# A change to a kernel

A Trainium2 kernel in Tile. Each change is traced through the code before it is run; then its result is given, and at the end why.

## The inputs

From the reference program:

~~~python
kernel_name = 'mk_adaln_d1_jaxref_r4_9b2dc8'
~~~

The reference program's inputs, by name, type and shape:

~~~text
L0_attn_x: float32 [4, 512, 512]
L0_attn_ln1_g: float32 [512]
L0_attn_ln1_b: float32 [512]
L0_attn_ln2_g: float32 [512]
L0_attn_ln2_b: float32 [512]
L0_attn_tm_decay: float32 [512]
L0_attn_tm_first: float32 [512]
L0_attn_tm_mk: float32 [1, 1, 512]
L0_attn_tm_mv: float32 [1, 1, 512]
L0_attn_tm_mr: float32 [1, 1, 512]
L0_attn_Wk: float32 [512, 512]
L0_attn_Wv: float32 [512, 512]
L0_attn_Wr: float32 [512, 512]
L0_attn_Wo: float32 [512, 512]
L0_attn_cm_mk: float32 [1, 1, 512]
L0_attn_cm_mr: float32 [1, 1, 512]
L0_attn_Wkey: float32 [2048, 512]
L0_attn_Wval: float32 [512, 2048]
L0_attn_Wcr: float32 [512, 512]
L0_ffn_Wsh_up: float32 [2, 512, 256]
L0_ffn_Wsh_down: float32 [2, 256, 512]
L0_ffn_Wrt_up: float32 [16, 512, 256]
L0_ffn_Wrt_down: float32 [16, 256, 512]
L0_ffn_W_router: float32 [512, 16]
L0_c: float32 [4, 512]
L0_wmod: float32 [512, 3072]
~~~

## The kernel

This version passes the check below. Parts that the changes do not touch are left out, as marked.

~~~python
from contextlib import ExitStack
import concourse.bass as bass
import concourse.tile as tile
from concourse import mybir
from concourse.masks import make_identity
from concourse._compat import with_exitstack
F32 = mybir.dt.float32
I32 = mybir.dt.int32
AF = mybir.ActivationFunctionType
ALU = mybir.AluOpType
AX = mybir.AxisListType
P = 128
B, T, H = 4, 512, 512
NT = T // P
NK = H // P
FF = 4 * H
NF = FF // P
NG = FF // H
D = 256
ND = D // P
E_SH, E_RT = 2, 16
TOP = 2
N = B * T
NTT = B * NT
N_SLOT = (TOP * N - E_RT) // P + E_RT
ROWS = N_SLOT * P
N_FIRST = 41
N_SURE = TOP * (B - 1) * T // P
EPS = 1e-5
N_ROW_TILES = 64
N_WARM = 6
AHEAD = 3
NEG = -1e38
(LN1_G, LN1_B, LN2_G, LN2_B, FIRST, MK, MV, MR, CK, CR) = range(10)
(SA, CA, GA, SB, CB, GB) = range(6)
@with_exitstack
def adaln_block(
    ctx: ExitStack,
    tc: tile.TileContext,
    x: bass.AP,
    c_t: bass.AP,
    w_mod: bass.AP,
    vecs: bass.AP,
    wk_t: bass.AP,
    wv_t: bass.AP,
    wr_t: bass.AP,
    wo_t: bass.AP,
    wkey_t: bass.AP,
    wval_t: bass.AP,
    wcr_t: bass.AP,
    sh_up: bass.AP,
    sh_down: bass.AP,
    rt_up: bass.AP,
    rt_down: bass.AP,
    w_router: bass.AP,
    out: bass.AP,
):
    tc_guard = tc.manual_schedule(engines={getattr(mybir.EngineType, e) for e in ("PE", "DVE", "Activation", "Pool", "SP")})
    ctx.enter_context(tc_guard)
    nc = tc.nc
    SMALL = dict(allow_small_or_imprecise_dtypes=True)
    const = ctx.enter_context(tc.tile_pool(name="const", bufs=1))
    wpool = ctx.enter_context(tc.tile_pool(name="w", bufs=8))
    tpool = ctx.enter_context(tc.tile_pool(name="t", bufs=N_ROW_TILES))
    stat = ctx.enter_context(tc.tile_pool(name="stat", bufs=8))
    dram = ctx.enter_context(tc.tile_pool(name="dram", bufs=1, space=bass.MemoryType.DRAM))
    psum = ctx.enter_context(tc.tile_pool(name="psum", bufs=4, space=bass.MemoryType.PSUM))
    def bank(name, tag="ps"):
        return psum.tile([P, 512], F32, tag=tag, name=name)
    def row_tile(name, shape=(P, H)):
        return tpool.tile(list(shape), F32, tag="t", name=name)
    def w_tile(name):
        return wpool.tile([P, NK, H], F32, tag="w", name=name)
    def load_w(src, name, parts=1):
        w = w_tile(name)
        n = NK // parts
        rows = src.rearrange("(k p) o -> p k o", p=P)
        for i in range(parts):
            nc.sync.dma_start(w[:, i * n : (i + 1) * n, :], rows[:, i * n : (i + 1) * n, :])
        return w
    def load_mod(i, parts=1):
        return load_w(w_mod[:, i * H : (i + 1) * H], f"wmod_{i}", parts)
    def load_x(b, t, name):
        xt = row_tile(name)
        nc.sync.dma_start(xt, x[b, t * P : (t + 1) * P, :])
        return xt
    cs = const.tile([P, NK, B], F32, tag="cs", name="cs")
    nc.sync.dma_start(cs, c_t)
    vec = const.tile([P, 10, NK], F32, tag="vec", name="vec")
    nc.sync.dma_start(vec, vecs)
    x1s = [None] * B
    x1s[0] = [load_x(0, t, f"x_0_{t}") for t in range(NT)]
    wm = {CA: load_mod(CA, parts=4), SA: load_mod(SA, parts=4)}
    wk, wv = load_w(wk_t, "wk"), load_w(wv_t, "wv")
    x1s[1] = [load_x(1, t, f"x_1_{t}") for t in range(NT)]
    wr, wo = load_w(wr_t, "wr"), load_w(wo_t, "wo")
    ident = const.tile([P, P], F32, tag="ident", name="ident")
    make_identity(nc, ident)
    minus_half = const.tile([P, 1], F32, tag="mhalf", name="minus_half")
    nc.gpsimd.memset(minus_half, -0.5)
    ones = const.tile([P, H], F32, tag="ones", name="ones")
    nc.gpsimd.memset(ones, 1.0)
    cs_wide = const.tile([P, NK, 32], F32, tag="cs_wide", name="cs_wide")
    nc.gpsimd.memset(cs_wide, 0.0)
    csig = const.tile([P, NK, B], F32, tag="csig", name="csig")
    nc.scalar.activation(csig, cs, AF.Sigmoid)
    nc.vector.tensor_mul(cs, cs, csig)
    nc.vector.tensor_copy(cs_wide[:, :, :B], cs)
    warm = bank("ps_warm", "acc")
    for i in range(N_WARM):
        nc.tensor.matmul(warm, ident, ones, start=(i == 0), stop=(i == N_WARM - 1))
    mod_d = dram.tile([6, B, H], F32, tag="mod", name="mod_d")
    def mod_products(rows):
        ps = bank(f"ps_mod_{rows[0]}", "acc")
        for k in range(NK):
            for j, i in enumerate(rows):
                nc.tensor.matmul(
                    ps[32 * j : 32 * (j + 1), :],
                    cs_wide[:, k, :],
                    wm[i][:, k, :],
                    start=(k == 0),
                    stop=(k == NK - 1),
                    tile_position=(0, 32 * j),
                )
        return ps
    def mod_rows(rows, ps):
        row = row_tile(f"row_{rows[0]}")
        n_gates = sum(i in (GA, GB) for i in rows)
        if n_gates:
            at = slice(0, 32 * n_gates)
            mag = row_tile(f"mag_{rows[0]}")
            nc.scalar.activation(mag[at, :], ps[at, :], AF.Abs, scale=2.0)
            nc.vector.tensor_scalar(row[at, :], ps[at, :], 0.0, 0.5, ALU.is_ge, ALU.subtract)
            nc.vector.scalar_tensor_tensor(row[at, :], mag[at, :], 0.5, row[at, :], ALU.max, ALU.mult)
        for j, i in enumerate(rows):
            at = slice(32 * j, 32 * j + B)
            if i in (CA, CB):
                nc.scalar.activation(row[at, :], ps[at, :], AF.Identity, bias=ones[at, 0:1])
            elif i in (SA, SB):
                nc.scalar.activation(row[at, :], ps[at, :], AF.Copy)
            nc.sync.dma_start(mod_d[i], row[at, :])
    def spread(i, b):
        t = row_tile(f"mod_{i}_{b}")
        nc.sync.dma_start(t, mod_d[i, b : b + 1, :].broadcast_to([P, H]))
        return t
    def spread_first(i):
        ps = bank(f"ps_first_{i}", "ps")
        if i == CA:
            nc.tensor.matmul(ps, ones[0:1, :P], ones[0:1, :], start=True, stop=False)
        for k in range(NK):
            nc.tensor.matmul(
                ps, cs[:, k, 0:1].broadcast_to([P, P]), wm[i][:, k, :], start=(k == 0 and i != CA), stop=(k == NK - 1)
            )
        return ps
    def statistics(src, name):
        st = stat.tile([P, 6], F32, tag="st", name=f"st_{name}")
        nc.vector.bn_stats(st, src)
        mv = stat.tile([P, 2], F32, tag="mv", name=f"mv_{name}")
        nc.vector.bn_aggr(mv, st)
        rstd = stat.tile([P, 1], F32, tag="rstd", name=f"rstd_{name}")
        nc.vector.tensor_scalar(rstd, mv[:, 1:2], EPS, None, ALU.add)
        nc.gpsimd.tensor_tensor(rstd, rstd, minus_half, ALU.pow)
        return mv, rstd
    def modulated(dst, src, s, gain, bias):
        mv, rstd = s
        nc.vector.scalar_tensor_tensor(dst, src, mv[:, 0:1], gain, ALU.subtract, ALU.mult)
        nc.vector.scalar_tensor_tensor(dst, dst, rstd, bias, ALU.mult, ALU.add)
    def shift_of(s, name):
        mv, rstd = s
        nm = stat.tile([P, 1], F32, tag="nm", name=f"nm_{name}")
        nc.vector.scalar_tensor_tensor(nm, mv[:, 0:1], -1.0, rstd, ALU.mult, ALU.mult)
        return nm
    def normed(src, s, name):
        mv, rstd = s
        nm = shift_of(s, name)
        n = row_tile(f"xn_{name}")
        nc.scalar.activation(n, src, AF.Identity, scale=rstd, bias=nm)
        return n
    def turned(xn, k, name, tag):
        ps = bank(f"ps_t_{name}_{k}", tag)
        for t in range(NT):
            nc.tensor.transpose(ps[:, t * P : (t + 1) * P], xn[t][:, k * P : (k + 1) * P], ident)
        return ps
    def affine(ps, k, gain, bias, name):
        hT = row_tile(f"hT_{name}_{k}", (P, T))
        nc.scalar.activation(hT, ps, AF.Identity, scale=vec[:, gain, k : k + 1], bias=vec[:, bias, k : k + 1])
        return hT
    def mixed(hT, k, m, name, late=None):
        t = row_tile(f"mix_{name}_{m}_{k}", (P, T))
        nc.scalar.activation(t, hT, AF.Copy, scale=vec[:, m, k : k + 1])
        if m == MR:
            u = row_tile(f"shift_{name}_{m}_{k}", (P, T))
            nc.scalar.activation(u, hT, AF.Copy, scale=inv[:, m - MK, k : k + 1])
            nc.gpsimd.tensor_add(t[:, 1:], t[:, 1:], u[:, : T - 1])
        else:
            def shifted():
                nc.vector.scalar_tensor_tensor(
                    t[:, 1:], hT[:, : T - 1], inv[:, m - MK, k : k + 1], t[:, 1:], ALU.mult, ALU.add
                )
            shifted() if late is None else late.append(shifted)
        return t
    time_mixes, channel_mixes = [None] * B, [None] * B
    gate_sums = {}
    spreads = {}
    early = {}
    def time_loads(b):
        if x1s[b] is None:
            x1s[b] = [load_x(b, t, f"x_{b}_{t}") for t in range(NT)]
        spreads[b] = spread(CA, b), spread(SA, b)
    def mix_steps(xn, gain, bias, mixes, out, name, tag):
        ps = turned(xn, 0, name, tag)
        late = []
        yield
        for k in range(NK):
            ready, late = late, []
            nc.scalar.activation(
                ps, ps, AF.Identity, scale=vec[:, gain, k : k + 1], bias=vec[:, bias, k : k + 1]
            )
            for m in mixes:
                out[m].append(mixed(ps, k, m, name, late))
            if k + 1 < NK:
                ps = turned(xn, k + 1, name, tag)
            for shifted in ready:
                shifted()
            yield
        for shifted in late:
            shifted()
    def time_front(b):
        xt = x1s[b]
        ca, sa = spreads.pop(b)
        s0, s1, xn = {}, {}, {}
        def a(t):
            s0[t] = early[b][t] if b in early else statistics(xt[t], f"ln0_{b}_{t}")
        def m(t):
            modulated(xt[t], xt[t], s0[t], ca, sa)
            s1[t] = statistics(xt[t], f"ln1_{b}_{t}")
        def n(t):
            xn[t] = normed(xt[t], s1[t], f"ln1_{b}_{t}")
# ... lines 239 to 254 left out
        yield from mix_steps(xn, LN1_G, LN1_B, (MK, MV, MR), time_mixes[b], f"ln1_{b}", "acc")
    def channel_front(b, tag):
        xt = x1s[b]
        s, xn = {}, {}
        for half in (0, 2, 4):
            for t in (half, half + 1):
                if t < NT:
                    s[t] = statistics(xt[t], f"ln2_{b}_{t}")
                if t >= 2:
                    xn[t - 2] = normed(xt[t - 2], s[t - 2], f"ln2_{b}_{t - 2}")
            yield
        channel_mixes[b] = {i: [] for i in (CK, CR)}
        yield from mix_steps(xn, LN2_G, LN2_B, (CK, CR), channel_mixes[b], f"ln2_{b}", tag)
# ... lines 268 to 285 left out
    def project(w, acts, m, ps):
        for k in range(NK):
            nc.tensor.matmul(ps, w[:, k, m * P : (m + 1) * P], acts[k], start=(k == 0), stop=(k == NK - 1))
    def project_tokens(w, acts, t, ps):
        for k in range(NK):
            nc.tensor.matmul(ps, acts[k][:, t * P : (t + 1) * P], w[:, k, :], start=(k == 0), stop=(k == NK - 1))
    rws = [None] * B
    pend = []
    def flush():
        while pend:
            pend.pop(0)()
    def exponents(b, m, ps_k):
        p, e1, e2 = (row_tile(f"{n}_{b}_{m}", (P, T)) for n in ("p", "e1", "e2"))
        nc.scalar.activation(e2, ps_k, AF.Relu, scale=-1.0, bias=over[:, 1, m : m + 1])
        nc.scalar.activation(e1, ps_k, AF.Relu, bias=over[:, 0, m : m + 1])
        nc.scalar.activation(e2, e2, AF.Exp, scale=-1.0)
        nc.scalar.activation(e1, e1, AF.Exp, scale=-1.0)
        nc.scalar.activation(e1, e1, AF.Copy, scale=0.0)
        return p, e1, e2
    def fraction(b, m, ps_v, p, e1, e2):
        av = row_tile(f"av_{b}_{m}", (P, T))
        nc.gpsimd.tensor_add(p, e1, e2)
        nc.vector.tensor_mul(av, e2, ps_v)
        nc.gpsimd.tensor_add(av, av, e1)
        return p, av
    def gated(b, m, ps_r, p, e2):
        er = row_tile(f"er_{b}_{m}", (P, T))
        nc.scalar.activation(er, ps_r, AF.Exp, scale=-1.0)
        def divide():
            nc.vector.scalar_tensor_tensor(p, er, 1.0, p, ALU.add, ALU.mult)
            nc.vector.reciprocal(p, p)
            nc.gpsimd.tensor_mul(e2, e2, p)
        pend.append(divide)
        rws[b].append(e2)
    def k_step(b, m):
        ps = bank(f"ps_k_{b}_{m}")
        project(wk, time_mixes[b][MK], m, ps)
        yield
        out = exponents(b, m, ps)
        flush()
        return out
    def v_step(b, m, st, tag="ps"):
        ps = bank(f"ps_v_{b}_{m}", tag)
        project(wv, time_mixes[b][MV], m, ps)
        yield
        out = fraction(b, m, ps, *st)
        flush()
        return out
    def r_step(b, m, st):
        ps = bank(f"ps_r_{b}_{m}")
        project(wr, time_mixes[b][MR], m, ps)
        yield
        gated(b, m, ps, *st)
    def o_steps(b):
        flush()
        for t in range(NT):
            ps = bank(f"ps_o_{b}_{t}", "acc")
            project_tokens(wo, rws[b], t, ps)
            nc.vector.tensor_add(x1s[b][t], x1s[b][t], ps)
            yield
        rws[b] = None
    def time_first():
# ... lines 348 to 370 left out
        for k in range(NK):
            hTs.append(affine(turns[k], k, LN1_G, LN1_B, f"ln1_{b}"))
            mx[MK].append(mixed(hTs[k], k, MK, f"ln1_{b}"))
            for m in range(NK):
                nc.tensor.matmul(
                    kps[m], wk[:, k, m * P : (m + 1) * P], mx[MK][k], start=(k == 0), stop=(k == NK - 1)
                )
        for m in (MV, MR):
            for k in range(NK):
                mx[m].append(mixed(hTs[k], k, m, f"ln1_{b}"))
        yield
        sts = [exponents(b, m, kps[m]) for m in range(2)]
        for m in range(NK):
            st = yield from v_step(b, m, sts[m], "acc")
            if m + 2 < NK:
                sts.append(exponents(b, m + 2, kps[m + 2]))
            yield from r_step(b, m, st)
            if m == 0:
# ... lines 389 to 393 left out
        ps = mod_products(rows)
# ... lines 395 to 397 left out
    def time_mix(b):
        rws[b] = []
        if 1 < b < B - 1:
            time_loads(b + 1)
        for m in range(NK):
            st = yield from k_step(b, m)
            st = yield from v_step(b, m, st)
            yield from r_step(b, m, st)
            if m == 0 and b > 1:
                yield from o_steps(b - 1)
        time_mixes[b] = None
    h3_d = dram.tile([N, H], F32, tag="h3_d", name="h3_d")
    h3s = [None] * B
    HT, NF2 = T // 2, NF // 2
    N_PAIR = NF2 // 2
    (A11, S2, S1, A12, S3, S4, A22) = range(7)
    keys_d = dram.tile([N_PAIR, P, 7 * H], F32, tag="keys_d", name="keys_d")
    keys = {}
    def load_keys(b, p):
        lo = wpool.tile([P, 4, H], F32, tag="w", name=f"keys_{b}_{p}_lo")
        hi = wpool.tile([P, 4, H], F32, tag="w", name=f"keys_{b}_{p}_hi")
        blocks = [lo[:, i, :] for i in range(4)] + [hi[:, i, :] for i in range(3)]
        keys[b, p] = [t.rearrange("p (k f) -> p k f", k=NK // 2) for t in blocks]
        if b == 0:
            for i, f, h in ((A11, 0, 0), (A12, 0, 1), (S3, 1, 0), (A22, 1, 1)):
                at = f * (FF // 2) + p * HT
                rows = wkey_t[h * HT : (h + 1) * HT, at : at + HT]
                nc.sync.dma_start(keys[b, p][i], rows.rearrange("(k p) f -> p k f", p=P))
        else:
            nc.sync.dma_start(lo, keys_d[p, :, : 4 * H].rearrange("p (i o) -> p i o", i=4))
            nc.sync.dma_start(hi[:, :3, :], keys_d[p, :, 4 * H :].rearrange("p (i o) -> p i o", i=3))
        return lo, hi
    loaded = {}
    def key_sums(p):
        k = keys[0, p]
        nc.vector.tensor_add(k[S1], k[S3], k[A22])
        nc.vector.tensor_sub(k[S2], k[S1], k[A11])
        nc.vector.tensor_sub(k[S3], k[A11], k[S3])
        nc.vector.tensor_sub(k[S4], k[A12], k[S2])
    def keep_keys(p):
        lo, hi = loaded.pop(p)
        nc.sync.dma_start(keys_d[p, :, : 4 * H].rearrange("p (i o) -> p i o", i=4), lo)
        nc.sync.dma_start(keys_d[p, :, 4 * H :].rearrange("p (i o) -> p i o", i=3), hi[:, :3, :])
    (Q11, Q12, Q21, Q22, T1, T2, T3, T4) = range(8)
    sums_d = dram.tile([4, P, NF2 * HT], F32, tag="sums_d", name="sums_d")
    quarters = {}
    def load_quarter(b, q):
        w = wpool.tile([P, NF2, HT], F32, tag="w", name=f"wval_{b}_{q}")
        if q >= T1:
            nc.sync.dma_start(w, sums_d[q - T1].rearrange("p (k o) -> p k o", k=NF2))
        else:
            i, j = divmod(q, 2)
            rows = wval_t[i * (FF // 2) : (i + 1) * (FF // 2), j * HT : (j + 1) * HT]
            nc.sync.dma_start(w, rows.rearrange("(k p) o -> p k o", p=P))
        return w
    def value_sums():
        def load(n):
            t = [row_tile(f"wsum_{n}_{q}", (P, 2, HT)) for q in range(4)]
            for q in range(4):
                i, j = divmod(q, 2)
                at = i * (FF // 2) + n * 2 * P
                rows = wval_t[at : at + 2 * P, j * HT : (j + 1) * HT]
                nc.sync.dma_start(t[q], rows.rearrange("(k p) o -> p k o", p=P))
            return t
        def store(n, t):
            at = slice(n * 2 * HT, (n + 1) * 2 * HT)
            for i, q in ((T1, Q11), (T3, Q12), (T2, Q22), (T4, Q21)):
                nc.sync.dma_start(sums_d[i - T1, :, at].rearrange("p (k o) -> p k o", k=2), t[q])
# ... lines 466 to 468 left out
        for n in range(N_PAIR):
            t = ahead.pop(0)
            nc.vector.tensor_sub(t[Q11], t[Q12], t[Q11])
            nc.vector.tensor_sub(t[Q12], t[Q22], t[Q12])
# ... lines 473 to 477 left out
            if n + 2 < N_PAIR:
                ahead.append(load(n + 2))
            yield
        store(*done)
    def front_and_sums():
# ... lines 483 to 491 left out
        t = wpool.tile([P, 4, NK // 2, HT], F32, tag="w", name="wcr_sums")
# ... lines 493 to 498 left out
    def channel_mix(b):
        xk, xr = channel_mixes[b][CK], channel_mixes[b][CR]
        x1, ga = x1s[b], gas.pop(b)
        B11, B12, B21, B22 = [
            [xk[i * NK // 2 + k][:, j * HT : (j + 1) * HT] for k in range(NK // 2)] for i in range(2) for j in range(2)
        ]
        terms = {}
        def key_terms(n):
            name, one, other = (("T1", B12, B11), ("T3", B22, B12), ("T2", B22, "T1"), ("T4", B21, "T2"))[n]
            t = row_tile(f"{name}_{b}", (P, NK // 2, HT))
            terms[name] = [t[:, k, :] for k in range(NK // 2)]
            for k in range(NK // 2):
                nc.vector.tensor_sub(terms[name][k], one[k], terms.get(other, other)[k] if isinstance(other, str) else other[k])
        def copied(name, ps):
            t = row_tile(f"{name}_{b}")
            nc.scalar.activation(t, ps, AF.Copy)
            return t
        def gate_product(ps, acts, w, fresh):
            for k in range(NK // 2):
                for j in range(2):
                    nc.tensor.matmul(
                        ps[:, j * HT : (j + 1) * HT],
                        acts[k][:, j * P : (j + 1) * P],
                        w[:, k, :],
                        start=(fresh and k == 0 and j == 0),
                        stop=(k == NK // 2 - 1 and j == 1),
                        skip_group_check=True,
                    )
        def gate_block(i, j):
            return wcr[:, i * NK // 2 : (i + 1) * NK // 2, j * HT : (j + 1) * HT]
        srs = {}
        def gate(i, j, v, out):
            nc.scalar.activation(out, v, AF.Sigmoid)
            both = out.rearrange("p (t o) -> p t o", t=2)
            row = ga[:, None, j * HT : (j + 1) * HT].broadcast_to([P, 2, HT])
            nc.gpsimd.tensor_tensor(both, both, row, ALU.mult)
            srs[i, j] = out
        flush()
        left = gate_sums.pop(b)
        xres = [load_x(b, t, f"xr_{b}_{t}") for t in range(NT)]
        X = bank(f"ps_gx_{b}", "acc")
        gate_product(X, left["A11"], gate_block(0, 0), True)
        g1 = copied("g1", X)
        Y = bank(f"ps_gy_{b}", "acc")
# ... lines 543 to 546 left out
        Z = bank(f"ps_gz_{b}", "acc")
# ... lines 548 to 565 left out
        def late():
            gate_product(Y, left["A22"], wct["T4"], False)
            nc.vector.tensor_add(g1, g1, Y)
            gate(1, 0, g1, g1)
        order_of = (Q11, T2, T1, Q21, T3, Q22, T4)
        def get(n):
            if n < len(order_of) and (b, order_of[n]) not in quarters:
                quarters[b, order_of[n]] = load_quarter(b, order_of[n])
        a11, a12, a21, a22 = ([None] * N_PAIR for _ in range(4))
        def key_product(ps, w, acts, fresh):
            for c in range(2):
                for k in range(NK // 2):
                    nc.tensor.matmul(
                        ps[:, c * HT : (c + 1) * HT],
                        w[:, k, c * P : (c + 1) * P],
                        acts[k],
                        start=(fresh and c == 0 and k == 0),
                        stop=(c == 1 and k == NK // 2 - 1),
                        skip_group_check=True,
                    )
        def silu(v, name, engine):
            s = row_tile(f"{name}_{b}")
            nc.scalar.activation(s, v, AF.Sigmoid)
            engine.tensor_mul(s, s, v)
            return s.rearrange("p (c t) -> p c t", c=2)
        def last_product(p, k, Y, c1):
            def do():
                key_product(Y, k[A22], terms["T4"], False)
                nc.vector.tensor_add(c1, c1, Y)
                a12[p] = silu(c1, f"a12_{p}", nc.vector)
                nc.vector.tensor_add(a21[p], a21[p], a22[p])
            return do
        for p in range(N_PAIR):
            k = keys.pop((b, p))
            X = bank(f"ps_kx_{b}_{p}", "acc")
            key_product(X, k[A11], B11, True)
            c1 = copied(f"kc1_{p}", X)
            late()
            if p + 1 < N_PAIR:
                loaded[p + 1] = load_keys(b, p + 1)
            else:
                get(0), get(1)
            Y = bank(f"ps_ky_{b}_{p}", "acc")
# ... lines 609 to 612 left out
            Z = bank(f"ps_kz_{b}_{p}", "acc")
# ... lines 614 to 633 left out
        def product(q, acts, ps, fresh, done=None, mid=None):
            w = quarters.pop((b, q))
            for half in range(2):
                pairs = range(half * N_PAIR // 2, (half + 1) * N_PAIR // 2)
# ... lines 638 to 655 left out
        def minus(dst, one, other):
            return lambda p: nc.vector.tensor_sub(dst[p], one[p], other[p])
        def result(i, j, part):
            sr = srs[i, j]
            nc.vector.tensor_mul(sr, sr, part)
            for t in range(2):
                x = x1[2 * i + t][:, j * HT : (j + 1) * HT]
                nc.vector.tensor_add(x, x, sr[:, t * HT : (t + 1) * HT])
        X = bank(f"ps_x_{b}", "acc")
# ... lines 665 to 667 left out
        Y = bank(f"ps_y_{b}", "acc")
# ... lines 669 to 672 left out
        Z = bank(f"ps_z_{b}", "acc")
# ... lines 674 to 694 left out
    def slots_by(b):
        return (TOP * (b + 1) * T - E_RT) // P + E_RT
    gates = const.tile([P, TOP, NTT], F32, tag="gates", name="gates")
    picks = [const.tile([P, NTT, E_RT], F32, tag=f"pick_{i}", name=f"pick_{i}") for i in range(TOP)]
    sums = const.tile([P, NTT + 1, E_RT], F32, tag="sums", name="sums")
    begun = const.tile([P, B + 1, E_RT], F32, tag="begun", name="begun")
    base = const.tile([P, B + 1], F32, tag="base", name="base")
    off_last = const.tile([P, E_RT], F32, tag="off_last", name="off_last")
    pos_i = const.tile([P, TOP, NTT], I32, tag="pos_i", name="pos_i")
    token_sum = const.tile([N_SLOT, P], F32, tag="token_sum", name="token_sum")
    token = const.tile([P, N_SLOT], I32, tag="token", name="token")
    behind = const.tile([1, N_SLOT], F32, tag="behind", name="behind")
    expert = [const.tile([1, n], I32, tag=f"expert_{n}", name=f"expert_{n}") for n in (N_SURE, N_SLOT)]
    used = const.tile([1, 1], I32, tag="used", name="used")
    def small(name, n, dtype=F32):
        return stat.tile([P, n], dtype, tag=name, name=name, bufs=1)
    def table(name, n=NT):
        return stat.tile([P, n, E_RT], F32, tag=name, name=name, bufs=1)
    def channel_back(b):
# ... lines 714 to 717 left out
        def pause(n):
            for _ in range(n if last else 0):
                yield
        def m(t):
            xn[t] = row_tile(f"h3r_{b}_{t}")
            modulated(xn[t], xt[t], s[t], cb, sb)
        def store(t):
            nc.sync.dma_start(h3_d[(b * NT + t) * P : (b * NT + t + 1) * P, :], xn[t])
        h3s[b] = []
        def chunk(k, ps):
            h = row_tile(f"h3_{b}_{k}", (P, T))
            if last and k % 2:
                nc.vector.tensor_copy(h, ps)
            else:
                nc.scalar.activation(h, ps, AF.Copy)
            h3s[b].append(h)
        for t in range(NT):
            s[t] = statistics(xt[t], f"ln3_{b}_{t}")
# ... lines 736 to 745 left out
        if last:
# ... lines 747 to 754 left out
            yield
        else:
            for half in (0, 2):
                pss = [turned(xn, k, f"ln3_{b}", "ps") for k in (half, half + 1)]
# ... lines 759 to 762 left out
        ps = bank(f"ps_l_{b}")
# ... lines 764 to 776 left out
        tiles = slice(b * NT, (b + 1) * NT)
        def widened(t):
            return t[:, :, None].broadcast_to(wide)
        def each(t):
            return t[:, None, :].broadcast_to(wide)
# ... lines 782 to 811 left out
        W = NT * E_RT
# ... lines 813 to 833 left out
        if b == 0:
            nc.vector.scalar_tensor_tensor(place, each(off), float(P), place, ALU.mult, ALU.add)
            nc.vector.tensor_copy(off_last, off)
        else:
            step, ge = small("step", E_RT), table("ge")
            nc.vector.tensor_sub(step, off, off_last)
# ... lines 840 to 845 left out
        pos = stat.tile([P, TOP, NT], F32, tag="pos", name=f"pos_{b}", bufs=1)
# ... lines 847 to 849 left out
        part = stat.tile([P, TOP, NT], I32, tag="part", name=f"part_{b}", bufs=1)
        slot_of, row_of = (stat.tile([P, TOP, NT], F32, tag=n, name=f"{n}_{b}", bufs=1) for n in ("slot_of", "row_of"))
# ... lines 852 to 876 left out
        if last:
# ... lines 878 to 887 left out
            yield
        else:
            ps = bank(f"ps_rows_{b}")
            for i in range(TOP):
# ... lines 892 to 900 left out
            if b == 0:
                nc.vector.tensor_copy(token_sum, ps[:N_SLOT, :P])
            else:
                nc.vector.tensor_add(token_sum, ps[:N_SLOT, :P], token_sum)
        nc.vector.tensor_scalar(ends[0:1, :], ends[0:1, :], base[0:1, b : b + 1], None, ALU.add)
        half = N_SLOT // 2 + 1
        tab, count = row_tile(f"behind_{b}", (1, half, E_RT)), row_tile(f"count_{b}", (1, N_SLOT))
        for lo in (0, half):
# ... lines 909 to 915 left out
            )
            nc.vector.tensor_reduce((count if b else behind)[:, lo:hi], tab[:, : hi - lo], AX.X, ALU.add)
        if b:
            nc.vector.tensor_add(behind, behind, count)
# ... lines 920 to 925 left out
        else:
            nc.vector.tensor_reduce(base[:, b + 1 : b + 2], begun[:, b + 1, :], AX.X, ALU.add)
            begun_rows[b + 1] = const.tile([P, E_RT], F32, tag=f"begun_rows_{b + 1}", name=f"begun_rows_{b + 1}")
# ... lines 929 to 934 left out
    y_d = dram.tile([ROWS, H], F32, tag="y_d", name="y_d")
    def clear_rest():
        zero = row_tile("zero")
        nc.gpsimd.memset(zero, 0.0)
        for s in range(N_FIRST, N_SLOT):
            nc.sync.dma_start(y_d[s * P : (s + 1) * P, :], zero)
    def expert_tile(name):
        w = wpool.tile([P, NK * D + ND * H], F32, tag="w", name=name)
        wu = w[:, : NK * D].rearrange("p (k d) -> p k d", k=NK)
        wd = w[:, NK * D :].rearrange("p (k h) -> p k h", k=ND)
        return wu, wd
    def load_shared(e):
        wu, wd = expert_tile(f"wsh_{e}")
        nc.sync.dma_start(wu, sh_up[e].rearrange("(k p) d -> p k d", p=P))
        nc.sync.dma_start(wd, sh_down[e].rearrange("(k p) h -> p k h", p=P))
        return wu, wd
    def shared_up(b, halves=False):
        mids[b] = []
        for wu, _ in shared:
            for m in range(ND):
# ... lines 955 to 962 left out
                nc.scalar.activation(act, ps, AF.Gelu)
                mids[b].append(act)
                if not halves:
                    yield
        h3s[b] = None
    def down_products(b, t, ps, js):
        for j in js:
            nc.tensor.matmul(
                ps,
                mids[b][j][:, t * P : (t + 1) * P],
                shared[j // ND][1][:, j % ND, :],
                start=(j == 0),
                stop=(j == len(mids[b]) - 1),
            )
    def scaled_onto(b, t, part):
        add = row_tile(f"add_{b}_{t}")
        nc.vector.tensor_mul(add, part, gbs[b])
        nc.vector.tensor_add(x1s[b][t], x1s[b][t], add)
    def down_bank(b, t):
        return bank(f"ps_down_sh_{b}_{t}", "acc")
    def shared_down(b, halves=False):
        for t in range(NT):
            ps = down_bank(b, t)
            if halves:
                down_products(b, t, ps, (0, 1))
                yield
                down_products(b, t, ps, (2, 3))
                yield
            else:
                down_products(b, t, ps, range(4))
            scaled_onto(b, t, ps)
            if not halves:
                yield
    def fetch_weights(s):
        e = nc.sync.value_load(expert[s >= N_SURE][0:1, s : s + 1], min_val=0, max_val=E_RT - 1)
        wu, wd = expert_tile(f"wrt_{s}")
        nc.sync.dma_start(wu, rt_up[bass.ds(e, 1)].rearrange("o (k p) d -> p (o k) d", p=P))
        nc.sync.dma_start(wd, rt_down[bass.ds(e, 1)].rearrange("o (k p) h -> p (o k) h", p=P))
        return wu, wd
    def fetch_rows(s):
        xg = row_tile(f"xg_{s}")
        nc.gpsimd.indirect_dma_start(
            out=xg,
            out_offset=None,
            in_=h3_d,
            in_offset=bass.IndirectOffsetOnAxis(ap=token[:, s : s + 1], axis=0),
        )
        return xg
    def fetch(s):
        return (fetch_rows(s), *fetch_weights(s))
    def turn(s, xg, wu, wd):
        ps = bank(f"ps_xt_{s}")
        for k in range(NK):
            nc.tensor.transpose(ps[:, k * P : (k + 1) * P], xg[:, k * P : (k + 1) * P], ident)
        xt = row_tile(f"xt_{s}", (P, NK, P))
        nc.vector.tensor_copy(xt.rearrange("p k t -> p (k t)"), ps)
        return s, xt, wu, wd
    def up(s, xt, wu, wd):
        ps = bank(f"ps_up_{s}")
        for k in range(NK):
            nc.tensor.matmul(ps[:, :D], xt[:, k, :], wu[:, k, :], start=(k == 0), stop=(k == NK - 1))
        act = row_tile(f"act_{s}", (P, D))
        nc.scalar.activation(act, ps[:, :D], AF.Gelu)
        return s, act, wd
    def turn_mid(s, act, wd):
        ps = bank(f"ps_at_{s}", "acc")
        for j in range(ND):
            nc.tensor.transpose(ps[:, j * P : (j + 1) * P], act[:, j * P : (j + 1) * P], ident)
        at = row_tile(f"at_{s}", (P, ND, P))
        nc.vector.tensor_copy(at.rearrange("p k t -> p (k t)"), ps[:, : ND * P])
        return s, at, wd
    def down(s, at, wd):
        ps = bank(f"ps_down_{s}", "acc")
        for j in range(ND):
            nc.tensor.matmul(ps, at[:, j, :], wd[:, j, :], start=(j == 0), stop=(j == ND - 1))
        y = row_tile(f"y_{s}")
        nc.scalar.activation(y, ps, AF.Copy)
        return s, y
    def keep(s, y):
        nc.sync.dma_start(y_d[s * P : (s + 1) * P, :], y)
    def slots(lo, hi, ready=None):
        steps = [turn, up, turn_mid, down, keep]
        flight = [None] * len(steps)
        ready = ready or [fetch(s) for s in range(lo, lo + AHEAD)]
        for s in range(lo, hi + len(steps) - 1):
            args = (s, *ready.pop(0)) if s < hi else None
            for i, step in enumerate(steps):
                done = step(*args) if args is not None else None
                args, flight[i] = flight[i], done
            if s + AHEAD < hi:
                ready.append(fetch(s + AHEAD))
            yield s
    got = {}
    def gather(b, t):
        n = b * NT + t
        got[b, t] = []
        for c in range(TOP):
            y = row_tile(f"y_{c}_{n}")
            nc.gpsimd.indirect_dma_start(
                out=y,
                out_offset=None,
                in_=y_d[: slots_by(b) * P, :],
                in_offset=bass.IndirectOffsetOnAxis(ap=pos_i[:, c, n : n + 1], axis=0),
            )
            got[b, t].append(y)
    def gates_of(b, t):
        n = b * NT + t
        return [gates[:, c, n : n + 1] for c in range(TOP)]
    def routed(b, t, engine=None):
        g0, g1 = gates_of(b, t)
        y0, y1 = got.pop((b, t))
        if engine is nc.vector:
            nc.vector.tensor_scalar(y1, y1, g1, None, ALU.mult)
        else:
            nc.scalar.activation(y1, y1, AF.Copy, scale=g1)
        nc.vector.scalar_tensor_tensor(y0, y0, g0, y1, ALU.mult, ALU.add)
        scaled_onto(b, t, y0)
    def store_out(b, t):
        nc.sync.dma_start(out[b, t * P : (t + 1) * P, :], x1s[b][t])
    def weave(main, back, plan=()):
        plan = iter(plan)
        for _ in main:
            for _ in range(next(plan, 1)):
                next(back, None)
    def drain(back):
        for _ in back:
            pass
    def chained(*parts):
        for p in parts:
            yield from p()
    inv = const.tile([P, 5, NK], F32, tag="inv", name="inv")
    nc.vector.tensor_scalar(inv, vec[:, MK : CR + 1, :], -1.0, 1.0, ALU.mult, ALU.add)
    over = const.tile([P, 2, NK], F32, tag="over", name="over")
    nc.vector.tensor_scalar(over[:, 0, :], vec[:, FIRST, :], -NEG, None, ALU.add)
    nc.vector.tensor_scalar(over[:, 1, :], vec[:, FIRST, :], -1.0, NEG, ALU.mult, ALU.add)
    first = time_first()
    next(first)
    order = const.tile([P, E_RT], F32, tag="order", name="order")
    nc.gpsimd.iota(order, pattern=[[-1, E_RT]], base=E_RT, channel_multiplier=0, **SMALL)
    ramp = const.tile([P, P], F32, tag="ramp", name="ramp")
    nc.gpsimd.iota(ramp, pattern=[[1, P]], base=0, channel_multiplier=0, **SMALL)
    number = const.tile([P, NTT], F32, tag="number", name="number")
    nc.gpsimd.iota(number, pattern=[[P, NTT]], base=0, channel_multiplier=1, **SMALL)
    nc.gpsimd.memset(sums[:, 0, :], 0.0)
    nc.gpsimd.memset(begun[:, 0, :], 0.0)
    nc.gpsimd.memset(base[:, 0:1], 0.0)
    ahead = const.tile([P, P], F32, tag="ahead", name="ahead")
    nc.gpsimd.affine_select(
        ahead, ones[:, :P], pattern=[[1, P]], base=0, channel_multiplier=-1, compare_op=ALU.is_gt, fill=0.0
    )
    square = [P, E_RT, E_RT]
    upto = const.tile(square, F32, tag="upto", name="upto")
    nc.gpsimd.affine_select(
        upto,
        ones[:, 0:1, None].broadcast_to(square),
        pattern=[[1, E_RT], [-1, E_RT]],
        base=0,
        channel_multiplier=0,
        compare_op=ALU.is_ge,
        fill=0.0,
    )
    router = const.tile([P, NK, 32], F32, tag="router", name="router")
    nc.gpsimd.memset(router, 0.0)
    back = time_front(1)
    for _ in range(4):
        next(back)
    weave(first, back, (1, 1, 1, 1, 0, 0, 0))
    drain(back)
    for b in range(1, B):
        if b + 1 < B:
            back = chained(lambda: time_front(b + 1))
        else:
            wcr = load_w(wcr_t, "wcr")
            loaded[0] = load_keys(0, 0)
            back = front_and_sums()
            gas[0] = spread(GA, 0)
        weave(time_mix(b), back, (2, 2, 1, 2) if b == 1 else ())
        drain(back)
    nc.sync.dma_start(router[:, :, :E_RT], w_router.rearrange("(k p) e -> p k e", p=P))
    for b in range(B):
        parts = []
        if b + 1 < B:
            parts.append(lambda: channel_front(b + 1, "ps"))
        if b >= 1:
            parts.append(lambda: channel_back(b - 1))
        if b + 1 < B:
            parts.append(lambda: gate_terms(b + 1))
        back = chained(*parts)
        plan = {0: [1] * 3 + [0] * 16, B - 1: [1] * 4 + [0, 0, 1] * 4}
        weave(channel_mix(b), back, plan.get(b, ()))
        drain(back)
        if b == 0:
            clear_rest()
    shared = [load_shared(e) for e in range(E_SH)]
    gbs = [spread(GB, b) for b in range(B)]
    mids = [None] * B
    weights = [fetch_weights(s) for s in range(AHEAD)]
    cover = [(shared_up, 0), (shared_up, 1), (shared_down, 0)]
    back = channel_back(B - 1)
    weave(chained(*[lambda f=f, b=b: f(b, True) for f, b in cover]), back)
    drain(back)
    ready = [(fetch_rows(s), *weights[s]) for s in range(AHEAD)]
    groups = chained(lambda: shared_down(1), lambda: shared_up(2))
    last_ups = shared_up(B - 1)
    at = [slots_by(b) + 5 for b in range(B - 1)]
    for s in slots(0, N_FIRST, ready):
        if s >= slots_by(0) - 1 and (s - slots_by(0)) % 2:
            next(groups, None)
        for b in range(B - 2):
            if 0 <= s - at[b] < NT:
                gather(b, s - at[b])
            if 0 <= s - at[b] - 2 < NT:
                routed(b, s - at[b] - 2)
            if 0 <= s - at[b] - 3 < NT:
                store_out(b, s - at[b] - 3)
        if s >= slots_by(B - 2) + 4:
            for t in range(2):
                gather(B - 2, 2 * (s - slots_by(B - 2) - 4) + t)
        if s >= N_FIRST:
            next(last_ups)
    drain(groups)
    drain(last_ups)
    for t in range(NT):
        routed(B - 2, t, nc.vector)
    n_used = nc.values_load(used[0:1, 0:1], min_val=0, max_val=N_SLOT)
    with tc.If(n_used > N_FIRST):
        drain(slots(N_FIRST, N_SLOT))
    for t in range(NT):
        gather(B - 1, t)
    for b in (B - 2, B - 1):
        for t in range(NT if b < B - 1 else NT - 1):
            ps = down_bank(b, t)
            down_products(b, t, ps, range(4))
            scaled_onto(b, t, ps)
            store_out(b, t)
            if b < B - 1:
                routed(B - 1, t)
    last = x1s[B - 1][NT - 1]
    for at in (slice(0, HT), slice(HT, H)):
        ps = bank(f"ps_last_{at.start}", "acc")
        for j in range(4):
            nc.tensor.matmul(
                ps[:, :HT],
                mids[B - 1][j][:, (NT - 1) * P :],
                shared[j // ND][1][:, j % ND, at],
                start=(j == 0),
                stop=(j == 3),
            )
        add = row_tile(f"add_last_{at.start}", (P, HT))
        nc.vector.tensor_mul(add, ps[:, :HT], gbs[B - 1][:, at])
        nc.vector.tensor_add(last[:, at], last[:, at], add)
        nc.sync.dma_start(out[B - 1, (NT - 1) * P :, at], last[:, at])
_VECS = ["ln1_g", "ln1_b", "ln2_g", "ln2_b", "tm_first", "tm_mk", "tm_mv", "tm_mr", "cm_mk", "cm_mr"]
def kernel(**inputs):
    import numpy as _np
    import concourse.bacc as _bacc
    import concourse.tile as _tile
    from concourse import mybir as _mybir
    from concourse.bass_utils import run_bass_kernel_spmd as _run
    a = {k: _np.asarray(v) for k, v in inputs.items()}
    vecs = _np.stack([a[f"L0_attn_{n}"].reshape(NK, P) for n in _VECS])
    laid = {
        "x": a["L0_attn_x"],
        "c_t": a["L0_c"].reshape(B, NK, P).transpose(2, 1, 0),
        "w_mod": a["L0_wmod"],
        "vecs": vecs.transpose(2, 0, 1),
        "wk_t": a["L0_attn_Wk"].T,
        "wv_t": a["L0_attn_Wv"].T,
        "wr_t": a["L0_attn_Wr"].T,
        "wo_t": a["L0_attn_Wo"].T,
        "wkey_t": a["L0_attn_Wkey"].T,
        "wval_t": a["L0_attn_Wval"].T,
        "wcr_t": a["L0_attn_Wcr"].T,
        "sh_up": a["L0_ffn_Wsh_up"],
        "sh_down": a["L0_ffn_Wsh_down"],
        "rt_up": a["L0_ffn_Wrt_up"],
        "rt_down": a["L0_ffn_Wrt_down"],
        "w_router": a["L0_ffn_W_router"],
    }
    nc = _bacc.Bacc("TRN2", target_bir_lowering=False, num_devices=1)
    arrays, args = {}, []
    for name, v in laid.items():
        v = _np.ascontiguousarray(v)
        arrays[f"in_{name}_dram"] = v
        dt = _mybir.dt.from_np(v.dtype)
        args.append(nc.dram_tensor(f"in_{name}_dram", v.shape, dt, kind="ExternalInput").ap())
    args.append(nc.dram_tensor("out_0_dram", (B, T, H), F32, kind="ExternalOutput").ap())
    with _tile.TileContext(nc) as tc:
        adaln_block(tc, *args)
    r = _run(nc, [arrays], core_ids=[0])
    return r.results[0]["out_0_dram"]
~~~

## The check

Each version is built for the chip and then run in the instruction-level simulator with its race detector on. The run must end, and the outputs must be finite and agree with the reference within bounds. A version can fail by a data race, a semaphore race, a deadlock, NaN or inf, wrong values, a read of memory that it has not written, or a refusal by the build. The simulator fills memory that was never written with NaN and refuses most reads of bytes that still belong to an earlier tile. Tile gives a tile its slot at its first write; tiles of one tag take their slots in the order in which the code first writes them, while other ready work may be reordered; a deadlock over slots is found when the kernel is built.

## Change 1, to the kernel above

~~~diff
--- before.py
+++ after.py
@@ -30,6 +30,7 @@
 N_ROW_TILES = 64
 N_WARM = 6
 AHEAD = 3
+N_HELD = 2
 NEG = -1e38
 (LN1_G, LN1_B, LN2_G, LN2_B, FIRST, MK, MV, MR, CK, CR) = range(10)
 (SA, CA, GA, SB, CB, GB) = range(6)
@@ -1184,19 +1185,26 @@
     drain(last_ups)
     for t in range(NT):
         routed(B - 2, t, nc.vector)
+    held = []
+    for t in range(N_HELD):
+        held.append(down_bank(B - 2, t))
+        down_products(B - 2, t, held[t], range(4))
     n_used = nc.values_load(used[0:1, 0:1], min_val=0, max_val=N_SLOT)
     with tc.If(n_used > N_FIRST):
         drain(slots(N_FIRST, N_SLOT))
     for t in range(NT):
         gather(B - 1, t)
-    for b in (B - 2, B - 1):
-        for t in range(NT if b < B - 1 else NT - 1):
+    for n in range(2 * NT - 1):
+        b, t = B - 2 + n // NT, n % NT
+        if n < N_HELD:
+            ps = held[n]
+        else:
             ps = down_bank(b, t)
             down_products(b, t, ps, range(4))
-            scaled_onto(b, t, ps)
-            store_out(b, t)
-            if b < B - 1:
-                routed(B - 1, t)
+        scaled_onto(b, t, ps)
+        store_out(b, t)
+        if 0 <= n - N_HELD < NT:
+            routed(B - 1, n - N_HELD)
     last = x1s[B - 1][NT - 1]
     for at in (slice(0, HT), slice(HT, H)):
         ps = bank(f"ps_last_{at.start}", "acc")
~~~

### Trace

1. Diff in order, without judgement.
   - a. `N_HELD = 2` is a new constant.
   - b. Before `values_load`, a list `held` takes `down_bank(B - 2, t)` for t = 0, 1 (PSUM, tag `acc`, one bank each). `down_products(B - 2, t, held[t], range(4))` fills each bank with four matmuls.
   - c. The two tail loops become one loop over n = 0..6, with `b, t = B - 2 + n // NT, n % NT`. For n < 2 it uses the held bank, otherwise a fresh `acc` bank.
   - d. `scaled_onto` and `store_out` run for every n. `routed(B - 1, n - N_HELD)` runs while 0 <= n - 2 < 4.

2. Indices of the new loop, with B = 4, NT = 4. n = 0..3 gives b = 2, t = 0..3. n = 4, 5, 6 gives b = 3, t = 0, 1, 2. The old loops covered (2,0)..(2,3) and (3,0)..(3,2), seven pairs, the same set. Tile (3,3) still belongs to the `ps_last_` code. `held[0]` pairs with (2,0) and `held[1]` with (2,1), each name `ps_down_sh_2_t` being created once.

3. Is anything read by the early matmuls not yet written? `down_products` reads `mids[2]` and `shared[j // ND][1]`. `mids[2]` comes from `shared_up(2)`, inside `groups = chained(lambda: shared_down(1), lambda: shared_up(2))`. `drain(groups)` precedes the new lines, so the list holds E_SH * ND = 4 tiles and its activations are already recorded. The middle of `shared_up` is left out, but `mids[b].append(act)` follows the `Gelu` write. `shared` was loaded long before. The stationary operand is a [128,128] slice in SBUF, the moving one [128,512] F32, the output one 2 KiB bank: all legal. RAW edges come from the tile accesses.

4. Does each held sum start clean? In `down_products`, `start=(j == 0)` and `stop=(j == len(mids[b]) - 1)`, so j = 0 starts and j = 3 stops. By the Trainium skill's PSUM page, a first matmul with the flag clears bits over its own 2 KiB bank and the quadrants written. Later groups in the `If` write other banks as long as the held tiles keep their slots. Their last readers come after the `If`, in `scaled_onto`, so the slots cannot be given away earlier. The sum is complete before the body starts and nothing accumulates onto it afterwards.

5. Can the `If` body run out of `acc` banks? The pool has `bufs=4` per tag, `ps` and `acc`, which is 8 banks of 8. Held tiles take two of four `acc` slots and two remain. In the body, `turn_mid` and `down` take `acc`; `turn` and `up` take the default `ps`.
   - First trips: s = 41 runs `turn(41)`. s = 42 runs `turn(42)`, `up(41)`. s = 43 adds `turn_mid(41)`, the first `acc` tile. s = 44 runs `turn_mid(42)` and then `down(41)`.
   - Middle trip s: `ps_at_{s-2}`, then `ps_down_{s-3}`, at most two new `acc` tiles.
   - N_SLOT = (2*2048 - 16)//128 + 16 = 31 + 16 = 47, so the last trip is s = 50, with `keep(46)` only.

6. Can one of those two slots wait for a reader behind the `If`? `ps_at_s` is freed by `nc.vector.tensor_copy(at..., ps[:, : ND * P])`, recorded in the same step. `ps_down_s` is freed by `nc.scalar.activation(y, ps, AF.Copy)`, also in the same step. Neither needs a later `acc` tile. The sequence at41, at42, down41, at43, down42 always finds its oldest tile's reader already ahead on DVE or ScalarE. Slots come from a free pool, so a held slot is skipped rather than waited for. If allocation turned strictly in a ring of four, the third body tile would meet a held slot and wait on a DVE read behind the `If`. The allocation model is a free pool given at first write, which does not lead there.

7. Does liveness across the conditional itself fail? Held tiles are written before the `If` and read after it, whether it is taken or skipped. `x1s[3]`, `gbs[3]` and `mids[3]` already cross it in the same way: `gbs[3]` arrives by DMA and `mids[3]` by ScalarE, both before the body and read after it. The new case is a PE-written PSUM tile read by DVE; the wait is on PE's clock, generated by Tile. Both branches then continue with the same code.

8. PE neighbours of the added matmuls: before them, the last products of slots 0..40 and of `last_ups`; after them, the body or the (2,2) products. Waiting at the front is only for two free `acc` slots. Earlier `acc` tiles have their readers recorded: `ps_down_40` by its activation inside `slots(0, N_FIRST)`, and those of `shared_down(1)` by `scaled_onto`. No reader needed by PE sits behind the new matmuls in program order.

9. Is the moved `routed(B - 1, ...)` before its consumers? n = 2, 3, 4, 5 give t = 0, 1, 2, 3. `store_out(3, 0)` is at n = 4, after routed at n = 2. (3,1): store n = 5, routed n = 3. (3,2): store n = 6, routed n = 4. For (3,3), routed is at n = 5 and the `ps_last_` adds come after n = 6. Thus every output of batch 3 includes its routed part. `got[3, t]` is filled by `gather(B - 1, t)` after the `If`, before the loop, and each key is popped once. The add order between the shared and routed parts stays routed first.

10. Batch 2: `routed(B - 2, t, nc.vector)` runs before the hold, updating `x1s[2][t]`; the DVE add in `scaled_onto(2, t, held[t])` follows, then `store_out`. No store precedes its add. Later writes to `x1s[2][t]`: none.

11. Row tiles: after the `If`, live ones are `x1s` 8, `mids` 8, `gbs` at most 4 and gathered y 8, plus short `add` tiles, well under 64. `add_2_0` and `add_2_1` now precede the first routed `add_3_0`; each is released by its own DVE add. No chain of slots turns back. New names `held`, `n`, `b`, `t` collide with no closure still unfinished: `groups` and `last_ups` are drained by then.

12. PSUM access together: DVE reads `held[0]` while PE fills a different bank for (2,2); two live tiles never share one bank. Same-bank order is by the tracked edges.

13. Weighing: every index, reader and store order closes. The riskiest new access is the DVE read of `held[0]` and `held[1]` behind the `If`, with only two `acc` banks left for its body. It closes on the body's own readers, `tensor_copy(at...)` and `activation(y, ps, AF.Copy)`, and on slots from a free pool. The remaining risk is a slot deadlock at build. The forecast is that the version passes.

Verdict before the run: it passes the check (chance of passing: 88 in 100).

### Result

The version deadlocked.

~~~text
DeadlockException: Deadlock detected!
Tile ps_at_41_6834 (needed by I-6718, BassTileConditionalBlock from kernel.py::1193) is waiting for a slot of tag 'acc' of pool 'psum' (bufs=4); only 2 of that tag's slots are held (by ps_down_sh_2_0_6694, ps_down_sh_2_1_6699), but this control-flow block can't start until as many are free as its body uses.
If the tiles on a line above must be live at the same time, raise bufs= for their tag or give some of them another tag.
  line 1258, in kernel: with _tile.TileContext(nc) as tc:
~~~

## Trying a fix

The message says that the conditional block cannot start: tag 'acc' has bufs=4, ps_down_sh_2_0 and ps_down_sh_2_1 hold 2 slots, and as many slots as the body uses must be free at its start. The body runs slots 41 to 46, writing one ps_at and one ps_down each, 12 `acc` tiles. The refusal shows that it reserves more than the two left. `held.append(down_bank(B - 2, t))` sets this off, because the readers in `scaled_onto(b, t, ps)` stand behind the block: it waits for releases that wait for it. A repair has to release both banks before the `If`. Four `ps` and four `acc` banks fill PSUM, so raising bufs offers no room. Adding both sums to `x1s[B - 2]` before the block keeps the early matmuls, and that tile crosses the block already.

~~~diff
--- before.py
+++ after.py
@@ -1186,8 +1186,8 @@
     for t in range(NT):
         routed(B - 2, t, nc.vector)
-    held = []
     for t in range(N_HELD):
-        held.append(down_bank(B - 2, t))
-        down_products(B - 2, t, held[t], range(4))
+        ps = down_bank(B - 2, t)
+        down_products(B - 2, t, ps, range(4))
+        scaled_onto(B - 2, t, ps)
     n_used = nc.values_load(used[0:1, 0:1], min_val=0, max_val=N_SLOT)
     with tc.If(n_used > N_FIRST):
@@ -1197,10 +1197,8 @@
     for n in range(2 * NT - 1):
         b, t = B - 2 + n // NT, n % NT
-        if n < N_HELD:
-            ps = held[n]
-        else:
+        if n >= N_HELD:
             ps = down_bank(b, t)
             down_products(b, t, ps, range(4))
-        scaled_onto(b, t, ps)
+            scaled_onto(b, t, ps)
         store_out(b, t)
         if 0 <= n - N_HELD < NT:
~~~

Both early banks now have their last reader, the multiply in `scaled_onto`, before the conditional, so no printed `acc` tile stays live across it and four slots can become free. The two `add` row tiles also end there; only `x1s`, live across the block before, carries the sums. Each of the seven pairs is still added once, after its routed part and before its store. A slot or ordering effect from a left-out line is the small remaining risk. Chance of passing: 95 in 100.

The patched version passed the check.

The run confirms that the check passes once both sums are read before the `If`; it does not print how many `acc` slots the body reserves, and the patched version was not run on a chip. The patch cures the fault and keeps the early matmuls, giving up only the adds' place behind the block. "A repair has to release both banks" is unproven: releasing one was not tried. No other printed place needs mending.

## Why change 1 failed

The deciding rule comes from the message: the control-flow block "can't start until as many are free as its body uses". It asks for the slots at entry, not one by one as the body's tiles are written and read. Before the change, each printed `acc` tile written ahead of the `If` also had its last access recorded ahead of it, so no release that the block needed stood behind it.

On a chip. The build stops while the instructions are being ordered, so no program exists and nothing reaches a chip.

The trace in hindsight. Step 5 went wrong. It correctly found "at most two new `acc` tiles" per trip, then assumed that the body takes slots one by one as its readers free them. It never asked what a whole conditional block must have free before it starts. Step 6 carried this on with "a held slot is skipped rather than waited for", which does not help a block that cannot be entered.

Step 4 had half the cycle in hand: "Their last readers come after the `If`, in `scaled_onto`". It took that as protection for the banks instead of as the release the block would need. Step 7 compared the held banks with tiles such as `x1s[3]` and `gbs[3]`, row tiles outside the four-slot tag. Step 8's "No reader needed by PE sits behind the new matmuls in program order" fails for the block that holds PE's next work. Step 13 repeated the error when it said that the access "closes on the body's own readers".

A conditional body is scheduled as one discrete unit. With that, the printed `bufs=4`, the two tiles held across and the body's use of the same tag pointed at the danger, though not at the exact number reserved.

To carry over. When a tile is written before a `tc.If` and read after it, check whether the body uses the same pool tag: as the message puts it, the block "can't start until as many are free as its body uses", so per-trip liveness inside the body does not settle the question.
